# A change to a kernel

A Trainium2 kernel in raw Bass. Each change is traced through the code before it is run; then its result is given, and at the end why.

## The inputs

From the reference program:

~~~python
kernel_name = 'mk_adj_resnorm_d4_adj_r2_ce3f48'
~~~

The reference program's inputs, by name, type and shape:

~~~text
x: float32 [5120, 64]
adj: float32 [5120, 5120]
L0_gnn_W_u: float32 [64, 64]
L0_gnn_diag_u: float32 [2048]
L0_gnn_par_u: float32 [2]
L0_gnn_W_i: float32 [64, 64]
L0_gnn_diag_i: float32 [3072]
L0_gnn_par_i: float32 [2]
L0_gnn_ln_gamma: float32 [64]
L0_gnn_ln_beta: float32 [64]
L2_gnn_W: float32 [128, 64]
L2_gnn_b: float32 [64]
L3_gnn_weight: float32 [4, 64, 64]
L3_gnn_bias: float32 [64]
~~~

## The kernel

This version passes the check below. Parts that the changes do not touch are left out, as marked.

~~~python
from contextlib import ExitStack
import concourse.bass as bass
from concourse import mybir
F32 = mybir.dt.float32
ALU = mybir.AluOpType
ACT = mybir.ActivationFunctionType
AX = mybir.AxisListType
P = 128
LN_EPS = 1e-5
L2_EPS = 1e-12
def build(nc, x, adj, w_u, diag_u, par_u, w_i, diag_i, par_i, gamma, beta, l2_w, l2_b, l3_w, l3_b, out):
    N, F = x.shape
    BLK = 512
    NB = N // BLK
    TB = BLK // P
    NT = N // P
    UB = diag_u.shape[0] // BLK
    UT = UB * TB
    SWEEPS = 6
    HEAD = (0,) + (SWEEPS - 1) * (2,)
    SLOW_ENDS = (1, 2)
    QUICK_ENDS = (3, 4)
    LATE_HEAD = 2
    REACH = 12
    HOLD, HELD = (3, 5), 3
    HT = TB // 2
    RING, NAT, NAT_FAR = 12, 6, 2
    SLOTS, BASE_SLOT = 16, 16
    BLOCKS = NB * NB
    COLUMN = NB // 2
    LATE = 8
    assert NB % 2 == 0 and RING >= NB + 2 and RING + NAT - NAT_FAR == SLOTS
    at_dram = nc.dram_tensor("a_transposed", [NB, NB, P, TB * BLK], F32, kind="Internal").ap()
    a_blocks = adj.rearrange("(t p) j -> p t j", p=P)
    x_rows = x.rearrange("(t p) f -> p t f", p=P)
    out_rows = out.rearrange("(t p) f -> p t f", p=P)
    ctx = ExitStack()
    with ctx:
        def sb(name, shape, dt=F32):
            return ctx.enter_context(nc.sbuf_tensor(name, shape, dt))
        def pb(name):
            return ctx.enter_context(nc.psum_tensor(name, [P, BLK], F32))
        def sem(name):
            return ctx.enter_context(nc.semaphore(name))
        blk = sb("blk", [P, SLOTS, TB, BLK])
        rows = sb("rows", [P, NT, F])
        part = sb("part", [P, N])
        row_part = sb("row_part", [P, NT, NB])
        inv_deg = sb("inv_deg", [P, NT])
        u_rows = sb("u_rows", [P, TB, F])
        u_turned = sb("u_turned", [P, BLK])
        x_turned = u_turned[0:F, :]
        ta, tb_, tc, centred = (sb(f"temp{k}", [P, TB, F]) for k in range(4))
        stats = sb("stats", [P, TB, nc.vector.BN_STATS_DIM])
        mean_var = sb("mean_var", [P, TB, nc.vector.BN_AGGR_DIM])
        row_sum = sb("row_sum", [P, TB])
        power_in = sb("power_in", [P, TB])
        power_out = sb("power_out", [P, TB])
        ident = sb("ident", [P, P])
        ident2 = sb("ident2", [P, F])
        w0 = sb("w0", [P, 2, F])
        first_copy = sb("first_copy", [P, 1])
        w2x = sb("w2x", [P, 2, F])
        w3x = sb("w3x", [P, 3, F])
        x_close = sb("x_close", [P, TB, F])
        u_last = x_close
        twice = sb("twice", [P, 2, F])
        wide = sb("wide", [P, 2, 2, F])
        diag_flat = sb("diag_flat", [NT, P])
        diag = sb("diag", [P, NT])
        par = sb("par", [P, 2, 2])
        par_prod = sb("par_prod", [P, 2])
        vec = sb("vec", [P, 4, F])
        minus_half = sb("minus_half", [P, TB])
        with nc.sbuf_tensor("nat_far", [P, NAT_FAR, TB, BLK], F32) as nat_far, \
                nc.sbuf_tensor("e", [P, NT, F], F32) as e_rows:
            pass
        vectors = sb("vectors", [P, NT, 2, F])
        with nc.sbuf_tensor("early_blk", [P, TB, BLK], F32) as early_blk:
            pass
        base = sb("base", [P, NT, F])
# ... lines 82 to 111 left out
        e_ready = sem("e_ready")
        nat_loaded = [sem(f"nat_loaded{k}") for k in range(NAT)]
        quarter_loaded = [sem(f"quarter_loaded{c}") for c in range(TB - 1)]
        nat_summed = sem("nat_summed")
        u_added = sem("u_added")
        u_copied = sem("u_copied")
        u_back = sem("u_back")
        u_ready = sem("u_ready")
        turned = sem("turned")
        at_evacuated = sem("at_evacuated")
        at_stored = [sem(f"at_stored{k}") for k in range(RING)]
        multiplied = sem("multiplied")
        h_added = sem("h_added")
        last_h_done = sem("last_h_done")
        hy_ready = sem("hy_ready")
        raw_loaded = [sem(f"raw_loaded{k}") for k in range(SLOTS + 1)]
        block_done = sem("block_done")
        own_copied = sem("own_copied")
        kept = sem("kept")
        own_added = sem("own_added")
        last_added = sem("last_added")
        y_added = sem("y_added")
        y_back = sem("y_back")
        y_used = sem("y_used")
        var_ready = sem("var_ready")
        pow_ready = sem("pow_ready")
        rows_ready = sem("rows_ready")
        out_ready = sem("out_ready")
        stored = sem("stored")
        block = ctx.enter_context(nc.Block())
        N_CONSTS, N_WEIGHTS = 4, 22
        N_ROOTS = 6 * NB
        BASES = (1, 2)
        def at(s, r):
            return NB - 1 - r if s % 2 == 0 else r
        BOTH, END, BEGIN, LAST = range(4)
        SPLIT = 4
        blocks = []
        after, mid, ahead = {}, {}, {}
        def then(what, s, r, where=None):
            after.setdefault(len(blocks), []).append((what, s, r))
            if where is not None:
                where.setdefault(len(blocks), []).append((what, s, r))
        for s in range(SWEEPS):
            head = HEAD[s]
            if s == SWEEPS - 1:
                for r in range(head + 1, NB):
                    blocks += [(s, r, q, END) for q in range(r)]
                    then("turn", s, r, mid)
                break
            if s == 0:
                for r in range(NB - 1):
                    blocks += [(s, r, q, BEGIN) for q in range(r + 1)]
                    then("keep", s, r)
                blocks += [(s, NB - 1, q, BEGIN) for q in range(NB - 1)]
            else:
                def diagonal(rows):
                    for r in rows:
                        blocks.append((s, r, r, BEGIN))
                        then("keep", s, r)
                for c in range(head):
                    diagonal([c])
                    blocks += [(s, r, c, BEGIN) for r in range(c + 1, head + 1)]
                    if c == 0 and s == LATE_HEAD:
                        then("turn", s, head, ahead)
                late = [head]
                for r in range(head + 1, NB - 1 if s in SLOW_ENDS else NB):
                    blocks += [(s, r, q, BOTH) for q in range(r - 1)]
                    if r % 2 == 1 and head + 2 < r < NB - 1:
                        diagonal(late)
                        late = []
                    blocks += [(s, r, r - 1, BOTH)]
                    then("turn", s, r, mid)
                    late.append(r)
                if s in SLOW_ENDS:
# ... lines 187 to 190 left out
                    blocks += [(s, r, q, LAST) for q in range(whole, r)]
                    then("turn", s, r, mid)
                    blocks += [(s, r, q, BEGIN) for q in range(whole, r)]
                    diagonal([r - 1])
# ... lines 195 to 200 left out
            then("keep", s, NB - 1)
            then("turn", s + 1, 0, mid)
            blocks += [(s + 1, r, 0, END) for r in range(1, after_head + 1)]
            blocks += second if s in (0, 1) else []
            for r in range(1, after_head + (0 if s + 1 == LATE_HEAD else 1)):
                then("turn", s + 1, r, ahead if s + 1 < SWEEPS - 1 else mid)
        both_at = {(s, r): b for b, events in after.items() for what, s, r in events if what == "both"}
        turn_at = {(s, r): b for b, events in after.items() for what, s, r in events if what == "turn"}
        for s in BASES:
            for r in range(NB):
                if r < 4:
                    b = turn_at[s, 4] + 1 + 2 * r
                elif r < NB - 2:
                    b = turn_at[s, r + 1] + 3
                elif r == NB - 2:
                    b = turn_at[s, NB - 1]
                else:
# ... lines 218 to 221 left out
                events = after.setdefault(b + 1, [])
                if ("turn", s + 1, 0) in events:
                    events.insert(events.index(("turn", s + 1, 0)), ("base", s, r))
                else:
                    events.append(("base", s, r))
        group = [(("both", "both", "own", "last")[which], s, r) for s, r, q, which in blocks]
        def opens(b):
            return group[b] not in group[:b]
        def closes(b):
            return group[b] not in group[b + 1:]
        in_both = [(s, r) for s in range(1, SWEEPS - 1) for r in range(HEAD[s] + 1, NB)]
        def n_kept(s, r):
            return sum(k <= (s, r) for k in in_both)
        def nat_slot(n):
            return RING + n % NAT if n % NAT < NAT - NAT_FAR else None
        def nat(n):
            return nat_far[:, n % NAT - (NAT - NAT_FAR)] if nat_slot(n) is None else blk[:, nat_slot(n)]
        left_turned = {n % RING: n for n in range(BLOCKS - RING, BLOCKS)}
        left_nat = {nat_slot(n): n for n in range(BLOCKS - NAT, BLOCKS) if nat_slot(n) is not None}
        spans, span_of = [[(i, NB - 1), []] for i in range(NB)], []
        for b, (s, r, q, which) in enumerate(blocks):
            key = at(s, r), at(s, q)
            found = [n for n in range(len(spans)) if spans[n][0] == key
                     and (n < NB and not spans[n][1]
                          or spans[n][1] and (b - spans[n][1][-1] <= REACH or s in HOLD and q < r <= HELD))]
            if found:
                spans[found[-1]][1].append(b)
# ... lines 249 to 254 left out
        last_use[BASE_SLOT] = -BLOCKS
        first_base = min(b for b, events in after.items() for what, s, r in events if what == "base")
        for slot in range(SLOTS):
            if slot in left_nat:
                last_use[slot] = left_nat[slot] - 2 * BLOCKS
            elif left_turned[slot] < BLOCKS - NB:
                last_use[slot] = left_turned[slot] - BLOCKS
            else:
# ... lines 263 to 265 left out
        for key, its in spans[NB:]:
            slot = min(range(SLOTS + (its[-1] < first_base)), key=lambda n: last_use[n])
            assert last_use[slot] < its[0]
            slot_of.append(slot)
# ... lines 270 to 272 left out
        def raw(slot):
            return early_blk[:, :, :] if slot == BASE_SLOT else blk[:, slot]
        def half(k):
            return slice(k % 2 * F, (k % 2 + 1) * F)
        def y_parts(s, r):
            return slice(0, P) if s == SWEEPS - 1 or r <= HEAD[s] else half(s - 1)
        @block.sync
        def _(sp):
            for n in range(BLOCKS):
                j, i = divmod(n, NB)
                if n >= NAT:
                    sp.wait_ge(turned, TB * (n - NAT + 1))
                    sp.wait_ge(u_added, n - NAT + 1)
                    sp.wait_ge(nat_summed, n - NAT + 1)
                if n == 0:
                    for c in range(TB - 1):
                        sp.dma_start(nat(0)[:, c, :], a_blocks[:, c, 0:BLK]).then_inc(quarter_loaded[c], 16)
                    sp.dma_start(nat(0)[:, TB - 1, :], a_blocks[:, TB - 1, 0:BLK]).then_inc(nat_loaded[0], 16)
                else:
                    sp.dma_start(nat(n), a_blocks[:, i * TB:(i + 1) * TB, j * BLK:(j + 1) * BLK])\
                        .then_inc(nat_loaded[n % NAT], 16)
                if n < NB:
                    tiles = slice(n * TB, (n + 1) * TB)
                    sp.dma_start(rows[:, tiles, :], x_rows[:, tiles, :]).then_inc(x_loaded[n], 16)
            n_there = [0] * RING
            def wait_stored(n):
                if n_there[n % RING] < n // RING + 1:
                    n_there[n % RING] = n // RING + 1
                    sp.wait_ge(at_stored[n % RING], 16 * n_there[n % RING])
            for (i, j), slot, b in loads:
                wait_stored(NB * j + i)
                if slot < RING:
                    wait_stored(left_turned[slot])
                if b >= 0:
                    sp.wait_ge(block_done, b + 1)
                elif slot == BASE_SLOT:
                    sp.wait_ge(u_added, BLOCKS)
                elif slot < RING:
                    sp.wait_ge(multiplied, left_turned[slot] + 1)
                else:
                    sp.wait_ge(turned, TB * (left_nat[slot] + 1))
                    sp.wait_ge(u_added, left_nat[slot] + 1)
                    sp.wait_ge(nat_summed, left_nat[slot] + 1)
                sp.dma_start(raw(slot).rearrange("p t n -> p (t n)"), at_dram[i, j])\
                    .then_inc(raw_loaded[slot], 16)
            for r in range(NB):
                sp.wait_ge(out_ready, r + 1)
                i = at(SWEEPS - 1, r)
                sp.dma_start(out_rows[:, i * TB:(i + 1) * TB, :], rows[:, i * TB:(i + 1) * TB, :])\
                    .then_inc(stored, 16)
            sp.wait_ge(stored, 16 * NB)
        @block.gpsimd
        def _(pool):
            nc.gpsimd.memset(ident[:, :], 0.0).then_inc(ident_ready, 1)
            pool.wait_ge(ident_ready, 1)
            nc.gpsimd.affine_select(out=ident[:, :], in_=ident[:, :], compare_op=ALU.not_equal, fill=1.0,
                                    base=0, pattern=[[-1, P]], channel_multiplier=1).then_inc(ident_ready, 1)
            with pool.Fori(0, N_ROOTS) as n:
                pool.wait_ge(var_ready, n + 1)
                nc.gpsimd.tensor_tensor(power_out[:, :], power_in[:, :], minus_half[:, :], ALU.pow)\
                    .then_inc(pow_ready, 1)
        @block.scalar
        def _(act):
            def const(dst, src, loaded=consts_loaded):
                act.dma_start(dst, src).then_inc(loaded, 16)
            const(diag_flat[0:UT, :], diag_u.rearrange("(t p) -> t p", p=P))
            const(diag_flat[UT:NT, :], diag_i.rearrange("(t p) -> t p", p=P))
            for h in range(2):
                const(w0[half(h), 0, :], w_u)
            const(par[:, 0, :], par_u.partition_broadcast(P), par_loaded)
            const(par[:, 1, :], par_i.partition_broadcast(P), par_loaded)
            act.wait_ge(ident_ready, 2)
            nc.scalar.activation(first_copy[:, :], ident[:, 0:1], ACT.Copy)
            def load_rows_of_l0():
                for k, v in enumerate((gamma, beta, l2_b, l3_b)):
                    const(vec[:, k, :], v.partition_broadcast(P), weights_loaded)
            def load_x_weights():
                for h in range(2):
                    const(w2x[half(h), 0, :], l2_w[0:F, :], weights_loaded)
                    const(w2x[half(h), 1, :], l2_w[F:2 * F, :], weights_loaded)
                    const(w3x[half(h), 0, :], l3_w[0], weights_loaded)
                    const(w3x[half(h), 1, :], l3_w[3], weights_loaded)
                    const(w3x[half(h), 2, :], l3_w[2], weights_loaded)
            def load_turn_weights():
                for h in range(2):
                    const(twice[half(h), 0, :], l2_w[F:2 * F, :], weights_loaded)
                    const(twice[half(h), 1, :], l3_w[3], weights_loaded)
                    for k in range(2):
                        const(wide[half(h), k, 1, :], l3_w[k + 1], weights_loaded)
            def store(n):
                j, i = divmod(n, NB)
                act.wait_ge(at_evacuated, TB * (n + 1))
                act.dma_start(at_dram[i, j], blk[:, n % RING].rearrange("p t n -> p (t n)"))\
                    .then_inc(at_stored[n % RING], 16)
            def n_stored(n):
                return max(0, n + 1 - max(0, LATE - n // NB))
            for n in range(BLOCKS):
                if n >= RING:
                    act.wait_ge(multiplied, n - RING + 1)
                    act.wait_ge(at_stored[n % RING], 16 * (n // RING))
                for t in range(TB):
                    act.wait_ge(turned, TB * n + t + 1)
                    nc.scalar.activation(blk[:, n % RING, t, :], ps_t[t][:, :], ACT.Copy)\
                        .then_inc(at_evacuated, 1)
                    if t == 0 and n % 2 == 1:
                        for k in range(n_stored(n - 2), n_stored(n)):
                            if k < n:
                                store(k)
                if n % 2 == 1 and n_stored(n) == n + 1:
                    store(n)
                if n == 0:
                    for h in range(2):
                        const(w0[half(h), 1, :], w_i, w_i_loaded)
                if n == NB + 1:
                    load_rows_of_l0()
                if n == NB + 5:
                    load_x_weights()
                if n == NB + 9:
                    load_turn_weights()
            def keep_own(b, s, r):
                act.wait_ge(block_done, b)
                act.wait_ge(y_back, NB * s + r + 1)
                i = at(s, r)
                parts = half(s - 1) if (s, r) in in_both else slice(0, P)
                nc.scalar.activation(part[parts, i * BLK:(i + 1) * BLK], ps_own[s == 0][r % 2][parts, :],
                                     ACT.Copy).then_inc(own_copied, 1)
            for b in sorted(after):
                for what, s, r in after[b]:
                    if what == "keep":
                        keep_own(b, s, r)
                    if what == "copy_x":
                        m = NB * (s - BASES[0]) + r
                        act.wait_ge(rows_ready, NB * s + r + 1)
                        nc.scalar.activation(x_close[:, :, :],
                                             vectors[:, at(s, r) * TB:(at(s, r) + 1) * TB, s % 2, :],
                                             ACT.Copy).then_inc(x_closed, 1)
                        if m > 0:
                            act.wait_ge(xw_ready, NB * s + r)
                        act.wait_ge(xt_ready, NB * s + r + 1)
                        nc.scalar.activation(u_turned[:, 0:HT * P], ps_xt[:, 0:HT * P], ACT.Copy)\
                            .then_inc(xt_copied, 1)
        @block.tensor
        def _(pe):
            pe.wait_ge(ident_ready, 2)
            def turn_diag():
                pe.wait_ge(consts_loaded, 16 * N_CONSTS)
                pe.matmul(diag_in, diag_flat[:, :], ident[0:NT, 0:NT], start=True, stop=True)\
                    .then_inc(diag_turned, 1)
            def turn_x_in(i):
                pe.wait_ge(x_loaded[i], 16)
                if i > 1:
                    pe.wait_ge(xw_used, i - 1)
                for u in range(HT):
                    mm = pe.transpose(ps_h[i % 2][:, u * P:(u + 1) * P],
                                      rows[:, i * TB + 2 * u:i * TB + 2 * u + 2, :].rearrange("p t f -> p (t f)"),
                                      ident[:, :])
                mm.then_inc(xt_ready, 1)
            def times_w(i):
                pe.wait_ge(xt_copied, i + 1)
                if i > 0:
                    pe.wait_ge(xw_used, i)
                pe.wait_ge(w_i_loaded if i >= UB else consts_loaded, 32 if i >= UB else 16 * N_CONSTS)
                for t in range(TB):
                    xw_t = (xw_even if t % 2 == 0 else xw_odd[i % 2])[:, t // 2, :]
                    mm = pe.matmul(xw_t, x_in_turned[i % 2][half(t), t // 2 * P:(t // 2 + 1) * P],
                                   w0[half(t), int(i >= UB), :], start=True, stop=True)
                mm.then_inc(xw_ready, 1)
            def turn_block(n):
                pe.wait_ge(nat_loaded[n % NAT], 16 * (n // NAT + 1))
                for t in range(TB):
                    if n > 0:
                        pe.wait_ge(at_evacuated, TB * (n - 1) + t + 1)
                    for c in range(TB):
                        mm = pe.transpose(ps_t[t][:, c * P:(c + 1) * P], nat(n)[:, c, t * P:(t + 1) * P],
                                          ident[:, :])
                    mm.then_inc(turned, 1)
            def turn_first():
                for c in range(TB):
                    if c < TB - 1:
                        pe.wait_ge(quarter_loaded[c], 16)
                    else:
                        pe.wait_ge(nat_loaded[0], 16)
                    for t in range(TB):
                        mm = pe.transpose(ps_t[t][:, c * P:(c + 1) * P], nat(0)[:, c, t * P:(t + 1) * P], ident[:, :])
                        if c == TB - 1:
                            mm.then_inc(turned, 1)
            def u_part(n):
                j, i = divmod(n, NB)
                pe.wait_ge(nat_loaded[n % NAT], 16 * (n // NAT + 1))
                if j == 0:
                    pe.wait_ge(e_ready, i + 1)
                elif j > 1 and i == 0:
                    pe.wait_ge(u_ready, j - 1)
                for c in range(TB):
                    mm = pe.matmul(ps_u[j % 2][half(c), :], e_rows[:, i * TB + c, :], nat(n)[:, c, :],
                                   start=i == 0 and c < 2, stop=i == NB - 1 and c >= TB - 2)
                mm.then_inc(u_added, 1)
            def u_turn_back(j):
                pe.wait_ge(u_copied, j + 1)
                for t in range(TB):
                    mm = pe.transpose(ps_u[j % 2][:, t * P:(t + 1) * P], u_turned[:, t * P:(t + 1) * P], ident[:, :])
                mm.then_inc(u_back, 1)
            def h_part(n):
                pe.wait_ge(u_ready, n // NB + 1)
                pe.wait_ge(at_evacuated, TB * (n + 1))
                if n > 1:
                    pe.wait_ge(h_added, n - 1)
                for t in range(TB):
                    mm = pe.matmul(ps_h[n % 2][half(t), :], u_rows[:, t, :], blk[:, n % RING, t, :],
                                   start=t < 2, stop=t >= TB - 2)
                mm.then_inc(multiplied, 1)
            for k in range(16):
                pe.transpose(ps_h[1][:, k % TB * P:(k % TB + 1) * P], ident[:, :], ident[:, :])
# ... lines 486 to 510 left out
            TURN = (None, as_it_is, twice[:, 0, :], wide[:, 0].rearrange("p k f -> p (k f)"),
                    wide[:, 1].rearrange("p k f -> p (k f)"), None)
            def turn(s, r):
                i, n = at(s, r), NB * s + r
                if r > 0:
# ... lines 516 to 523 left out
                if s in (1, SWEEPS - 1):
                    for t in range(TB):
                        mm = pe.transpose(ps_t[n % 2][:, t * P:(t + 1) * P],
                                          part[:, i * BLK + t * P:i * BLK + (t + 1) * P], ident[:, :])
                    mm.then_inc(y_back, 1)
                    return
                dst = yw_wide[n % 2] if s in (3, 4) else yw[n % 2][0]
                for t in range(TB):
                    mm = pe.matmul(dst[:, t, :], part[:, i * BLK + t * P:i * BLK + (t + 1) * P],
                                   TURN[s], start=True, stop=True)
                mm.then_inc(y_back, 1)
            def turn_x(s, r):
                m = NB * (s - BASES[0]) + r
                pe.wait_ge(x_closed, m + 1)
                if m > 0:
                    pe.wait_ge(xt_copied, NB * s + r)
                    pe.wait_ge(xw_used, NB * s + r)
                else:
                    pe.wait_ge(own_copied, NB)
                for u in range(HT):
                    mm = pe.transpose(ps_xt[:, u * P:(u + 1) * P],
                                      x_close[:, 2 * u:2 * u + 2, :].rearrange("p t f -> p (t f)"), ident[:, :])
                mm.then_inc(xt_ready, 1)
            def times_x(s, r):
                pe.wait_ge(xt_copied, NB * s + r + 1)
                weights = (w2x if s == 1 else w3x)[:, 0:2, :].rearrange("p k f -> p (k f)")
                for t in range(TB):
                    mm = pe.matmul(xw[t % 2][:, t // 2, :],
                                   u_turned[half(t), t // 2 * P:(t // 2 + 1) * P],
                                   weights[half(t)], start=True, stop=True)
                mm.then_inc(xw_ready, 1)
            DO = {"turn": turn, "turn_x": turn_x, "times_x": times_x}
            def multiply_block(b):
# ... lines 557 to 589 left out
                for t in range(TB):
# ... lines 591 to 602 left out
                    mm = pe.matmul(acc, left, tiles[:, t, :], start=first, stop=last)
                mm.then_inc(block_done, 1)
            def last_h_part(e):
                if e < 2:
                    pe.wait_ge(h_added, BLOCKS - NB + e - 1)
                elif e >= len(ps_last_h):
                    pe.wait_ge(hy_ready, e - len(ps_last_h) + 1)
                for t in range(TB):
                    mm = pe.matmul(ps_last_h[e % len(ps_last_h)][half(t), :], u_last[:, t, :],
                                   blk[:, (BLOCKS - 1 - e) % RING, t, :],
                                   start=t < 2, stop=t >= TB - 2)
                mm.then_inc(last_h_done, 1)
            row_0 = [[b for b in range(len(blocks)) if blocks[b][0] == 0 and blocks[b][1] == r]
                     for r in range(NB - 2)]
            pe.wait_ge(at_evacuated, TB * BLOCKS)
            last_h_part(0)
            for e in range(NB):
# ... lines 620 to 623 left out
                for t in range(TB):
                    mm = pe.transpose(ps_t[e % 2][:, t * P:(t + 1) * P],
                                      part[:, i * BLK + t * P:i * BLK + (t + 1) * P], ident[:, :])
                mm.then_inc(y_back, 1)
                for k in range(1 if e == 0 else e + 4, min(e + 5, NB)):
                    last_h_part(k)
# ... lines 630 to 636 left out
        def _(dve):
            V = nc.vector
# ... lines 639 to 641 left out
            def by_pairs(t):
                return t[:, :, :].rearrange("p (t k) f -> p k t f", k=2)
            def copy_x_in(i):
                dve.wait_ge(xt_ready, i + 1)
                if i > 1:
                    dve.wait_ge(xw_ready, i - 1)
                V.tensor_copy(x_in_turned[i % 2], ps_h[i % 2][:, 0:HT * P]).then_inc(xt_copied, 1)
            def make_e(i):
                tiles = slice(i * TB, (i + 1) * TB)
                dve.wait_ge(xw_ready, i + 1)
                diag_i = diag[:, tiles].rearrange("p (t k) -> p k t", k=2)
                for k in range(2):
                    V.tensor_tensor(by_pairs(ta)[:, k], (xw_even, xw_odd[i % 2])[k],
                                    diag_i[:, k].unsqueeze(2).broadcast_to([P, HT, F]), ALU.mult)
                dve.drain().then_inc(xw_used, 1)
                V.tensor_tensor(e_rows[:, tiles, :], rows[:, tiles, :], ta[:, :, :], ALU.add).then_inc(e_ready, 1)
                dve.drain()
            def add_h(n):
                cols = slice(n % NB * BLK, (n % NB + 1) * BLK)
                dve.wait_ge(multiplied, n + 1)
                if n < NB:
                    V.tensor_copy(part[:, cols], ps_h[n % 2][:, :]).then_inc(h_added, 1)
                else:
                    V.tensor_tensor(part[:, cols], part[:, cols], ps_h[n % 2][:, :], ALU.add)\
                        .then_inc(h_added, 1)
            def copy_u(j):
                dve.wait_ge(u_added, NB * (j + 1))
                V.tensor_copy(u_turned[:, :], ps_u[j % 2][:, :]).then_inc(u_copied, 1)
            def copy_u_rows(j):
                dve.wait_ge(u_back, j + 1)
                V.reduce_sum((u_rows if j < NB - 1 else u_last)[:, :, :], back_halves[j % 2], AX.X).then_inc(u_ready, 1)
            def sum_rows(n):
                j, i = divmod(n, NB)
                dve.wait_ge(nat_loaded[n % NAT], 16 * (n // NAT + 1))
                V.reduce_sum(row_part[:, i * TB:(i + 1) * TB, j], nat(n), AX.X).then_inc(nat_summed, 1)
            def double_x(i):
                dve.wait_ge(weights_loaded, 16 * N_WEIGHTS)
                x_i = rows[:, i * TB:(i + 1) * TB, :]
                V.scalar_tensor_tensor(out=x_i, in0=x_i, scalar=2.0,
                                       in1=vec[:, 1, :].unsqueeze(1).broadcast_to([P, TB, F]),
                                       op0=ALU.mult, op1=ALU.add)
# ... lines 683 to 714 left out
            roots = [0]
            def ask_root():
                dve.drain().then_inc(var_ready, 1)
                roots[0] += 1
                return roots[0]
            def over_rows(v):
                return v.unsqueeze(2).broadcast_to([P, TB, F])
            def vec_rows(k):
                return vec[:, k, :].unsqueeze(1).broadcast_to([P, TB, F])
            def rows_of(t, i):
                return t[:, i * TB:(i + 1) * TB]
            def vectors_of(k, i):
                return rows_of(vectors, i)[:, :, k % 2, :]
            def moments(src):
                for t in range(TB):
                    V.bn_stats(stats[:, t, :], src[:, t, :])
                dve.drain()
                for t in range(TB):
                    V.bn_aggr(mean_var[:, t, :], stats[:, t, :])
                dve.drain()
            def norm(src, dst, meanwhile=None):
                moments(src)
                V.tensor_scalar(power_in[:, :], mean_var[:, :, 1], LN_EPS, None, ALU.add)
                asked = ask_root()
                V.tensor_tensor(centred[:, :, :], src[:, :, :], over_rows(mean_var[:, :, 0]), ALU.subtract)
                dve.drain()
                if meanwhile is not None:
                    meanwhile()
                dve.wait_ge(pow_ready, asked)
                V.tensor_tensor(dst, centred[:, :, :], over_rows(power_out[:, :]), ALU.mult)
            def times_plus(dst, left, by_row, right):
                for t in range(TB):
                    V.scalar_tensor_tensor(out=dst[:, t, :], in0=left[:, t, :], scalar=by_row[:, t:t + 1],
                                           in1=right[:, t, :], op0=ALU.mult, op1=ALU.add)
            def end_l0(i, n, meanwhile=None, soon=None):
                x_i = rows_of(rows, i)
                dve.wait_ge(y_back, n + 1)
# ... lines 752 to 759 left out
                dve.drain()
                dve.wait_ge(pow_ready, asked)
                times_plus(ta, tb_, power_out, x_i)
                dve.drain()
                norm(ta, vectors_of(0, i), meanwhile)
                dve.drain().then_inc(rows_ready, 1)
            def end_l1(i, n, meanwhile=None, soon=None):
                x_i = vectors_of(0, i)
                V.tensor_scalar(tb_[:, :, :], x_i, 0.9, 1.0, ALU.mult, ALU.add)
                dve.wait_ge(y_back, n + 1)
                V.reduce_sum(tc[:, :, :], y_halves[n % 2], AX.X)
                dve.drain().then_inc(y_used, 1)
                V.scalar_tensor_tensor(out=ta[:, :, :], in0=tc[:, :, :], scalar=0.01, in1=x_i,
                                       op0=ALU.mult, op1=ALU.mult)
                dve.drain()
                V.reduce_sum(row_sum[:, :], ta[:, :, :], AX.X)
                dve.drain()
                V.tensor_tensor(ta[:, :, :], tb_[:, :, :], over_rows(row_sum[:, :]), ALU.subtract)
                dve.drain()
                if soon is not None:
                    soon()
                norm(ta, vectors_of(1, i), meanwhile)
                dve.drain().then_inc(rows_ready, 1)
            def base_l2(i, n):
                dve.wait_ge(xw_ready, n + 1)
                deg_i = rows_of(inv_deg, i).rearrange("p (t k) -> p k t", k=2)
                for k in range(2):
                    V.tensor_tensor(by_pairs(ta)[:, k], xw[k][:, :, F:2 * F],
                                    deg_i[:, k].unsqueeze(2).broadcast_to([P, HT, F]), ALU.mult)
                    V.tensor_tensor(by_pairs(tb_)[:, k], xw[k][:, :, 0:F],
                                    vec[:, 2, :].unsqueeze(1).broadcast_to([P, HT, F]), ALU.add)
                dve.drain().then_inc(xw_used, 1)
                V.tensor_tensor(rows_of(base, i), ta[:, :, :], tb_[:, :, :], ALU.add)
                dve.drain()
            def end_l2(i, n, meanwhile=None, soon=None, at_last=None):
                x_i = vectors_of(1, i)
                dve.wait_ge(y_back, n + 1)
                times_plus(tb_, yw[n % 2][0], rows_of(inv_deg, i), rows_of(base, i))
                dve.drain().then_inc(y_used, 1)
                V.scalar_tensor_tensor(out=ta[:, :, :], in0=tb_[:, :, :], scalar=0.0, in1=tb_[:, :, :],
                                       op0=ALU.max, op1=ALU.mult)
                dve.drain()
                V.reduce_sum(row_sum[:, :], ta[:, :, :], AX.X)
                dve.drain()
                V.tensor_scalar(power_in[:, :], row_sum[:, :], L2_EPS * L2_EPS, None, ALU.max)
                asked = ask_root()
                V.tensor_scalar(tc[:, :, :], tb_[:, :, :], 0.0, None, ALU.max)
                dve.drain()
                if soon is not None:
                    soon()
                if meanwhile is not None:
                    meanwhile()
                dve.wait_ge(pow_ready, asked)
                times_plus(tb_, tc, power_out, x_i)
                dve.drain()
                norm(tb_, vectors_of(2, i), at_last)
                dve.drain().then_inc(rows_ready, 1)
            def base_l3(i, n):
                dve.wait_ge(xw_ready, n + 1)
                for k in range(2):
                    V.tensor_tensor(by_pairs(ta)[:, k], xw[k][:, :, 0:F],
                                    vec[:, 3, :].unsqueeze(1).broadcast_to([P, HT, F]), ALU.add)
                    V.tensor_copy(by_pairs(rows_of(rows, i))[:, k], xw[k][:, :, F:2 * F])
                dve.drain().then_inc(xw_used, 1)
                V.tensor_tensor(rows_of(base, i), ta[:, :, :], vectors_of(2, i), ALU.add)
                dve.drain()
            def end_t1(i, n, meanwhile=None, soon=None):
                dve.wait_ge(y_back, n + 1)
                V.tensor_copy(vectors_of(3, i), yw[n % 2][0]).then_inc(rows_ready, 1)
                V.tensor_tensor(rows_of(base, i), yw[n % 2][1], rows_of(base, i), ALU.add)
                dve.drain().then_inc(y_used, 1)
            def end_t2(i, n, meanwhile=None, soon=None):
                total = rows_of(base, i)
                dve.wait_ge(y_back, n + 1)
                V.scalar_tensor_tensor(out=vectors_of(4, i), in0=yw[n % 2][0], scalar=2.0, in1=rows_of(rows, i),
                                       op0=ALU.mult, op1=ALU.subtract).then_inc(rows_ready, 1)
                V.scalar_tensor_tensor(out=total, in0=yw[n % 2][1], scalar=2.0, in1=total,
                                       op0=ALU.mult, op1=ALU.add)
                dve.drain().then_inc(y_used, 1)
            def end_l3(i, n, meanwhile=None, soon=None):
                dve.wait_ge(y_back, n + 1)
                V.reduce_sum(tc[:, :, :], y_halves[n % 2], AX.X)
                dve.drain().then_inc(y_used, 1)
                V.scalar_tensor_tensor(out=ta[:, :, :], in0=tc[:, :, :], scalar=2.0, in1=rows_of(base, i),
                                       op0=ALU.mult, op1=ALU.add)
                dve.drain()
                norm(ta, rows_of(rows, i), meanwhile)
                dve.drain().then_inc(out_ready, 1)
            ENDS = (None, end_l1, end_l2, end_t1, end_t2, end_l3)
            def add_last_h(e):
                cols = slice((NB - 1 - e) * BLK, (NB - e) * BLK)
                dve.wait_ge(last_h_done, e + 1)
                V.tensor_tensor(part[:, cols], part[:, cols], ps_last_h[e % len(ps_last_h)][:, :], ALU.add)
                dve.drain().then_inc(hy_ready, 1)
            def add_ahead(e):
                for k in range(1 if e == 0 else e + 2, min(e + 3, NB)):
                    add_last_h(k)
            add_last_h(0)
            for e in range(NB):
                end_l0(NB - 1 - e, e, lambda: add_ahead(e))
            V.reduce_sum(inv_deg[:, :], row_part[:, :, :], AX.X)
            V.tensor_tensor(w3x[:, 0, :], w3x[:, 0, :], w3x[:, 2, :], ALU.subtract)
            V.tensor_tensor(wide[:, 0, 1, :], wide[:, 0, 1, :], twice[:, 1, :], ALU.subtract)
            V.tensor_copy(wide[:, 0, 0, :], ident2[:, :])
            V.tensor_copy(wide[:, 1, 0, :], twice[:, 1, :])
            dve.drain()
            V.tensor_scalar(inv_deg[:, :], inv_deg[:, :], 1.0, 1.0, ALU.add, ALU.max)
            dve.drain()
            V.reciprocal(inv_deg[:, :], inv_deg[:, :])
            dve.drain()
            head_at = {(s, r): b + 1 for b, (s, r, q, which) in enumerate(blocks)
                       if which == END and r <= HEAD[s] and closes(b)}
            def add_y(s, r):
                i = at(s, r)
                if r <= HEAD[s]:
                    dve.wait_ge(block_done, head_at[s, r])
                else:
                    dve.wait_ge(block_done, both_at[s, r] if (s, r) in both_at else turn_at[s, r])
                dve.wait_ge(own_copied, NB * s - r)
                if n_kept(s - 1, NB - 1 - r) > 0:
                    dve.wait_ge(own_added, n_kept(s - 1, NB - 1 - r))
                cols, parts = slice(i * BLK, (i + 1) * BLK), y_parts(s, r)
                V.tensor_tensor(part[parts, cols], part[parts, cols], ps_both[r % 2][parts, :], ALU.add)\
                    .then_inc(y_added, 1)
            def add_last(s, r):
                cols = slice(at(s, r) * BLK, (at(s, r) + 1) * BLK)
                dve.wait_ge(y_added, (NB - 1) * (s - 1) + r)
                dve.wait_ge(block_done, turn_at[s, r])
                V.tensor_tensor(part[:, cols], part[:, cols], ps_both[(r + 1) % 2][:, :], ALU.add)\
                    .then_inc(last_added, 1)
            keep_at = {(s, r): b for b, events in after.items() for what, s, r in events if what == "keep"}
            def keep_both(s, r):
                cols, parts = slice(at(s, r) * BLK, (at(s, r) + 1) * BLK), half(s)
                dve.wait_ge(y_back, NB * s + r + 1)
                V.tensor_copy(part[parts, cols], ps_both[r % 2][parts, :]).then_inc(kept, 1)
            def add_own(s, r):
                cols, parts = slice(at(s, r) * BLK, (at(s, r) + 1) * BLK), half(s)
                dve.wait_ge(kept, n_kept(s, r))
                dve.wait_ge(block_done, keep_at[s, r])
                V.tensor_tensor(part[parts, cols], part[parts, cols], ps_own[0][r % 2][parts, :], ALU.add)\
                    .then_inc(own_added, 1)
            done_early = [(SWEEPS - 1, 3), (SWEEPS - 1, 4)]
            for b in sorted(after):
                for what, s, r in after[b]:
                    i, n = at(s, r), NB * s + r
                    if what == "keep" and (s, r) in in_both:
                        add_own(s, r)
                    if what == "both":
                        add_y(s, r)
                    if what == "base":
                        (base_l2 if s == 1 else base_l3)(i, n)
                    if what == "turn":
                        early = range(1, HEAD[s] + 1)
                        def first_rows():
                            for k in early:
                                add_y(s, k)
                        if (s, r) in both_at:
                            add_last(s, r)
                        elif r > 0 and r not in early and (s, r) not in done_early:
                            add_y(s, r)
                        if r == 0 and s in QUICK_ENDS:
                            ENDS[s](i, n)
                            first_rows()
                        elif r == 0 and s == SWEEPS - 1:
                            first_rows()
                            ENDS[s](i, n)
                        elif s == SWEEPS - 1 and r == 2:
                            add_y(s, 3)
                            ENDS[s](i, n)
                        elif s == SWEEPS - 1 and r == 3:
                            ENDS[s](i, n, lambda: add_y(SWEEPS - 1, 4))
                        elif s == LATE_HEAD and r == 0:
                            ENDS[s](i, n, lambda: add_y(LATE_HEAD, 1), at_last=lambda: add_y(LATE_HEAD, 2))
                        else:
                            ENDS[s](i, n, first_rows if r == 0 else None)
                        if (s, r) in in_both:
                            keep_both(s, r)
_INS = ["x", "adj", "L0_gnn_W_u", "L0_gnn_diag_u", "L0_gnn_par_u", "L0_gnn_W_i", "L0_gnn_diag_i", "L0_gnn_par_i",
        "L0_gnn_ln_gamma", "L0_gnn_ln_beta", "L2_gnn_W", "L2_gnn_b", "L3_gnn_weight", "L3_gnn_bias"]
def kernel(**inputs):
    import numpy as np
    import concourse.bacc as bacc
    from concourse.bass_utils import run_bass_kernel_spmd
    nc = bacc.Bacc("TRN2", target_bir_lowering=False, num_devices=1)
    arrays, args = {}, []
    for name in _INS:
        a = np.ascontiguousarray(inputs[name])
        arrays[f"in_{name}"] = a
        args.append(nc.dram_tensor(f"in_{name}", a.shape, mybir.dt.from_np(a.dtype), kind="ExternalInput").ap())
    out = nc.dram_tensor("out_0", arrays["in_x"].shape, F32, kind="ExternalOutput").ap()
    build(nc, *args, out)
    r = run_bass_kernel_spmd(nc, [arrays], core_ids=[0])
    return r.results[0]["out_0"]
~~~

## The check

Each version is built for the chip and then run in the instruction-level simulator with its race detector on. The run must end, and the outputs must be finite and agree with the reference within bounds. A version can fail by a data race, a semaphore race, a deadlock, NaN or inf, wrong values, a read of memory that it has not written, or a refusal by the build. The simulator fills memory that was never written with NaN and refuses most reads of bytes that still belong to an earlier tile.

## Change 1, to the kernel above

~~~diff
--- before.py
+++ after.py
@@ -51,6 +51,7 @@
         u_turned = sb("u_turned", [P, BLK])
         x_turned = u_turned[0:F, :]
         ta, tb_, tc, centred = (sb(f"temp{k}", [P, TB, F]) for k in range(4))
+        out_rows_centred = [centred, tb_]
         stats = sb("stats", [P, TB, nc.vector.BN_STATS_DIM])
         mean_var = sb("mean_var", [P, TB, nc.vector.BN_AGGR_DIM])
         row_sum = sb("row_sum", [P, TB])
@@ -136,6 +137,8 @@
         var_ready = sem("var_ready")
         pow_ready = sem("pow_ready")
         rows_ready = sem("rows_ready")
+        out_centred = sem("out_centred")
+        out_scaled = sem("out_scaled")
         out_ready = sem("out_ready")
         stored = sem("stored")
         block = ctx.enter_context(nc.Block())
@@ -316,7 +319,10 @@
                 sp.dma_start(raw(slot).rearrange("p t n -> p (t n)"), at_dram[i, j])\
                     .then_inc(raw_loaded[slot], 16)
             for r in range(NB):
-                sp.wait_ge(out_ready, r + 1)
+                if r < NB - 1:
+                    sp.wait_ge(out_scaled, r + 1)
+                else:
+                    sp.wait_ge(out_ready, 1)
                 i = at(SWEEPS - 1, r)
                 sp.dma_start(out_rows[:, i * TB:(i + 1) * TB, :], rows[:, i * TB:(i + 1) * TB, :])\
                     .then_inc(stored, 16)
@@ -396,10 +402,20 @@
                 parts = half(s - 1) if (s, r) in in_both else slice(0, P)
                 nc.scalar.activation(part[parts, i * BLK:(i + 1) * BLK], ps_own[s == 0][r % 2][parts, :],
                                      ACT.Copy).then_inc(own_copied, 1)
+            def scale_out(r):
+                i = at(SWEEPS - 1, r)
+                act.wait_ge(out_centred, r + 1)
+                act.wait_ge(pow_ready, N_ROOTS - NB + r + 1)
+                for t in range(TB):
+                    mm = nc.scalar.activation(rows[:, i * TB + t, :], out_rows_centred[r % 2][:, t, :], ACT.Copy,
+                                              scale=power_out[:, t:t + 1])
+                mm.then_inc(out_scaled, 1)
             for b in sorted(after):
                 for what, s, r in after[b]:
                     if what == "keep":
                         keep_own(b, s, r)
+                    if what == "turn" and s == SWEEPS - 1 and r < NB - 1:
+                        scale_out(r)
                     if what == "copy_x":
                         m = NB * (s - BASES[0]) + r
                         act.wait_ge(rows_ready, NB * s + r + 1)
@@ -843,8 +859,18 @@
                 V.scalar_tensor_tensor(out=ta[:, :, :], in0=tc[:, :, :], scalar=2.0, in1=rows_of(base, i),
                                        op0=ALU.mult, op1=ALU.add)
                 dve.drain()
-                norm(ta, rows_of(rows, i), meanwhile)
-                dve.drain().then_inc(out_ready, 1)
+                if n == NB * SWEEPS - 1:
+                    norm(ta, rows_of(rows, i), meanwhile)
+                    dve.drain().then_inc(out_ready, 1)
+                    return
+                r = n - NB * (SWEEPS - 1)
+                moments(ta)
+                if r > 0:
+                    dve.wait_ge(out_scaled, r)
+                V.tensor_scalar(power_in[:, :], mean_var[:, :, 1], LN_EPS, None, ALU.add)
+                ask_root()
+                V.tensor_tensor(out_rows_centred[r % 2][:, :, :], ta[:, :, :], over_rows(mean_var[:, :, 0]), ALU.subtract)
+                dve.drain().then_inc(out_centred, 1)
             ENDS = (None, end_l1, end_l2, end_t1, end_t2, end_l3)
             def add_last_h(e):
                 cols = slice((NB - 1 - e) * BLK, (NB - e) * BLK)
@@ -898,7 +924,7 @@
                 dve.wait_ge(block_done, keep_at[s, r])
                 V.tensor_tensor(part[parts, cols], part[parts, cols], ps_own[0][r % 2][parts, :], ALU.add)\
                     .then_inc(own_added, 1)
-            done_early = [(SWEEPS - 1, 3), (SWEEPS - 1, 4)]
+            done_early = [(SWEEPS - 1, 3)]
             for b in sorted(after):
                 for what, s, r in after[b]:
                     i, n = at(s, r), NB * s + r
@@ -926,8 +952,6 @@
                         elif s == SWEEPS - 1 and r == 2:
                             add_y(s, 3)
                             ENDS[s](i, n)
-                        elif s == SWEEPS - 1 and r == 3:
-                            ENDS[s](i, n, lambda: add_y(SWEEPS - 1, 4))
                         elif s == LATE_HEAD and r == 0:
                             ENDS[s](i, n, lambda: add_y(LATE_HEAD, 1), at_last=lambda: add_y(LATE_HEAD, 2))
                         else:
~~~

### Trace

1. The hunks, in order.
- `out_rows_centred = [centred, tb_]`: a Python list over two existing SBUF tensors, no allocation.
- Semaphores `out_centred` and `out_scaled` are added.
- SP: output stores wait `out_scaled >= r + 1` for r < NB - 1, and `out_ready >= 1` for the last.
- ACT: `scale_out(r)` reads `out_rows_centred[r % 2]` and `power_out`, writes `rows`, and increments `out_scaled`.
- ACT's event loop calls it at each last-sweep turn except the last.
- DVE `end_l3`: the last row keeps `norm` with `out_ready`. Other rows do moments, a conditional wait, `power_in`, `ask_root`, a centred write and `out_centred`.
- `done_early` loses (SWEEPS - 1, 4), and the branch that ran `add_y(SWEEPS - 1, 4)` inside row 3 is gone.

2. Are the counts of the roots right? `end_l0` has a root ahead of its `norm` (its `asked` wait is printed, the asking line is left out), so 2 per row. `end_l1` asks 1, `end_l2` 2 and `end_l3` 1. The sum is 6 per row, matching `N_ROOTS = 6 * NB`. The last NB roots belong to the last sweep, so row r needs `pow_ready >= N_ROOTS - NB + r + 1`, exactly the ACT wait. For r = 0 that is 5*NB + 1. The new branch still calls `ask_root()` once, so Pool's loop receives all its increments.

3. SP counts. Rows 0 to NB-2 each increment `out_scaled` once, on the fourth activation. ACT is strict FIFO in the Trainium skill's PSUM page, and the increment is attached to the last of the four. Each activation writes its own tile column t, so an earlier one is only a matter of in-order completion on one engine. `out_ready` is now incremented once, by row NB-1, and SP waits for 1. The last store reads `rows` that `norm` wrote before `dve.drain()`. The SP side closes.

4. Operands of `scale_out`. The input is SBUF [P, F] F32, the output is `rows[:, i * TB + t, :]` F32 in SBUF, and the scale is `power_out[:, t:t + 1]`, a [P, 1] pointer operand, which the ScalarE page allows. The function is Copy, already used on ACT. The bias is left at its default. Nothing there is illegal. `power_out` for this row is written by Pool before `pow_ready`, and the centred rows by DVE before the drain that increments `out_centred`. Both waits are present.

5. Does ACT's write to `rows` clash with DVE? The `rows` of block i were last read on DVE in `end_t2` (`in1=rows_of(rows, i)`), in sweep 4. `end_l3` reads `base`, not `rows`. DVE reaches `out_centred` for that row later, after drains, and ACT waits for it. The write is ordered.

6. Does removing the early `add_y(5, 4)` lose an addition or create a cycle? At the turn event (5, 4): `r > 0`, `early = range(1, 3)`, `(5, 4)` is no longer in `done_early`, and it is not in `both_at`, so `add_y(5, 4)` runs. The order of y additions remains 1, 2, 3, 4, 5, only later relative to row 3's end. It waits `block_done` at `turn_at[5, 4]`, a block PE issues before that turn. Row 3's `end_l3` before it needs `y_back` of row 3, whose addition was already made in row 2. It also needs `out_scaled >= 3`, which needs ACT's `scale_out(2)`, fed by DVE's own row 2 and Pool. No link goes back to row 4. PE's own waits inside `turn` are partly left out, but those that count additions count them in an unchanged order. No deadlock is visible.

7. ACT order. The last sweep's turn for r = 0 is appended after `then("keep", s, NB - 1)` of sweep 4, so every keep precedes `scale_out(0)`. `copy_x` belongs to sweeps 1 and 2. Thus `scale_out(0)` blocks nothing that DVE row 0 needs. DVE row 1 waits `out_scaled >= 1`, supplied by `scale_out(0)`, whose waits are met by row 0. This closes for every pair up to row NB-2.

8. Reuse of `power_in`, `power_out`, `centred` and `tb_` in the new branch.
- Row 0: no wait. The previous root was waited for on DVE in `norm` of `end_l2`, and only DVE read `centred` and `tb_` before. It writes `centred`.
- Row 1: waits `out_scaled >= 1`, so Pool has read `power_in` and ACT has read `power_out` and `centred`. It writes `tb_`.
- Row 2: waits for 2, then rewrites `centred`, read by `scale_out(0)`. Ordered.
- Row NB-2: waits `out_scaled >= NB - 2`. NB is even by the assertion, so it writes `out_rows_centred[0]`, which is `centred`.
All ordered.

9. Row NB-1 takes the other arm: `if n == NB * SWEEPS - 1: norm(...); ... return`. Is there a wait for `scale_out(NB-2)` there? The line `dve.wait_ge(out_scaled, r)` stands after the return, so it never runs for this row. `norm` runs `moments(ta)`, then `V.tensor_scalar(power_in[:, :], ...)`, `ask_root()`, then `V.tensor_tensor(centred[:, :, :], ...)`, and only afterwards `dve.wait_ge(pow_ready, asked)`.

10. Three accesses meet. First, ACT's `scale_out(NB-2)` reads `out_rows_centred[0]`, i.e. `centred`, and DVE's `norm` overwrites `centred`. Second, Pool's root for row NB-2 reads `power_in`, which DVE overwrites. `norm` used to end only after waiting for its own root, but the new branch never waits for it on DVE. Third, Pool's last root needs only `var_ready >= N_ROOTS` before writing `power_out`, while ACT may be reading `power_out` for row NB-2.

11. Does another semaphore close it? Between row NB-2's `out_centred` and this `norm`, DVE waits in `add_y(5, NB-1)`: `block_done`, `own_copied >= 5*NB - (NB - 1)` and perhaps `own_added`. Then comes `y_back >= 6*NB`. `own_copied` counts ACT copies of earlier sweeps, all issued before `scale_out(0)`. `block_done` and `y_back` come from PE. ACT's only increments from `scale_out(0)` on are `out_scaled`, and the value NB-1 is waited for by SP alone, which only stores. The left-out part of `turn` belongs to the passing code and cannot name the new semaphore. So no chain orders ACT's read before DVE's write. The PE work between rows usually leaves time, but time is not an order.

12. Weighing. Counts, operands, the moved addition and rows 0 to NB-2 hold. The last row's `norm` writes `power_in` and `centred` without any wait for Pool's and ACT's use of row NB-2, and Pool then rewrites `power_out` beside ACT. The missing order is there on every schedule, although values may well come out right. The forecast is a data race, met at `power_in` or `centred` in the last `end_l3`.

Verdict before the run: it fails with a data race (chance of passing: 6 in 100).

### Result

The version failed with a data race.

~~~text
RaceCondition: Single-core race (core 0)
WRITE(power_in) without proper synchronization with prior op READ(power_in) which is Pool instruction #125, but this WRITE is only synchronized with Pool instructions through #123.
Prior Instruction I-1097 :  PL TensorTensor wait:S[var_ready]>=R[Pool_tmp_1094] out=[dt.float32@power_out_set:[[4, 128], [1, 4]]] in=[dt.float32@power_in_set:[[4, 128], [1, 4]], dt.float32@minus_half_set:[[4, 128], [1, 4]]] op=AluOpType.pow  update:S[pow_ready]++1
Current Instruction I-11413 : DVE TensorScalarPtr out=[dt.float32@power_in_set:[[4, 128], [1, 4]]] in=[dt.float32@mean_var_set+1:[[8, 128], [2, 4]], 0.00001] op0=AluOpType.add reverse0=False op1=AluOpType.bypass reverse1=False apply_transpose=False is_tensor_scalar_addr=False is_scalar_tensor_tensor=False is_tensor_tensor_scan=False negate_second_output=False 
~~~

## Trying a fix

Steps 9 and 10 found it: Pool instruction #125 is row NB-2's root reading `power_in`, and DVE's I-11413, the last `norm`, overwrites it while synchronized only through #123. A wait for `out_scaled` at NB - 1 supplies that order and also protects `centred` and `power_out`.

~~~diff
--- before.py
+++ after.py
@@ -861,4 +861,5 @@
                 dve.drain()
                 if n == NB * SWEEPS - 1:
+                    dve.wait_ge(out_scaled, NB - 1)
                     norm(ta, rows_of(rows, i), meanwhile)
                     dve.drain().then_inc(out_ready, 1)
~~~

`scale_out(NB-2)` waits for its root before its fourth activation increments `out_scaled` to NB - 1, so the new wait follows Pool's read and ACT's reads. Exactly NB - 1 increments exist, none depending on the last row, so no deadlock follows. The last `norm` waits for its own root. No space is added. The residual risk is a second race or wrong values in accesses after the point where the first run stopped, and these look ordered. Chance of passing: 93 in 100.

The patched version passed the check.

The run confirms that the one added wait removes the reported race and that no second fault or deadlock follows in the simulator; the patched version was not run on a chip. The patch cures the fault. Standing before `norm`, the wait also holds back `moments(ta)`, which touches no shared buffer, so that overlap with ACT's scaling is given up. Between `moments` and the write of `power_in`, as in the other rows, it would order enough.

## Why change 1 failed

The deciding rule comes from the message: a write must be synchronized with the prior read of the same bytes. In the passing kernel every row of the last sweep ran `norm`, whose `dve.wait_ge(pow_ready, asked)` put Pool's read before DVE's next write of `power_in`, and DVE itself was the reader of `centred` and `power_out`.

The engines are independent and unsynchronized access is a real hazard, as the architecture page of the Trainium skill says. A chip could therefore scale row NB-2 wrongly, though the PE work between may usually hide it; not run.

The trace in hindsight. Step 9 decided it, by seeing that the wait stands after the `return`. Step 10 named the `power_in` pair that the message reports, and step 11 ruled out other orderings. The recount of six roots per row in step 2 holds, with `end_l0` partly left out.

Step 3 takes completion order among ACT's four activations from a strict FIFO queue, which is an inference. Step 6 rests partly on left-out lines of `turn`. The pass of the patched version settles both for the checker only. The three hazards of step 10 are gone there: the new wait precedes the last row's writes of `power_in` and `centred`, and the `var_ready` increment that starts Pool's last root.

To carry over. When a wait for another engine's result moves out of a shared helper and into a new consumer, check the one iteration that keeps the old helper: its first write of each shared buffer must be ordered, by its own wait or by an earlier one, after the preceding iteration's readers.
